# A change to a kernel

A Trainium2 kernel in Tile for eight cores. Each change is traced through the code before it is run; then its result is given, and at the end why.

## The inputs

From the reference program:

~~~python
kernel_name = 'mk_adaln_d1_jaxref_r8_442876'
~~~

The reference program's inputs, by name, type and shape, before any split over the cores:

~~~text
L0_attn_X: bfloat16 [4, 1024, 128]
L0_attn_Wq: bfloat16 [128, 128]
L0_attn_bq: bfloat16 [128]
L0_attn_Wk: bfloat16 [128, 128]
L0_attn_bk: bfloat16 [128]
L0_attn_Wv: bfloat16 [128, 128]
L0_attn_bv: bfloat16 [128]
L0_attn_Wo: bfloat16 [128, 128]
L0_attn_bo: bfloat16 [128]
L0_ffn_Wqkv: bfloat16 [6, 128, 3072]
L0_ffn_q_scale: bfloat16 [6, 64]
L0_ffn_k_scale: bfloat16 [6, 64]
L0_ffn_Wo: bfloat16 [6, 1024, 128]
L0_ffn_ln_g: bfloat16 [6, 128]
L0_ffn_ln_b: bfloat16 [6, 128]
L0_ffn_W1: bfloat16 [6, 128, 682]
L0_ffn_b1: bfloat16 [6, 682]
L0_ffn_W2: bfloat16 [6, 341, 128]
L0_ffn_b2: bfloat16 [6, 128]
L0_c: bfloat16 [4, 128]
L0_wmod: bfloat16 [128, 768]
~~~

## The kernel

This version passes the check below. Parts that the changes do not touch are left out, as marked.

~~~python
import numpy as np
import ml_dtypes
import concourse.bass as bass
from concourse import mybir
AF = mybir.ActivationFunctionType
ALU = mybir.AluOpType
bf = mybir.dt.bfloat16
f32 = mybir.dt.float32
T = 512
H = 34
W = H + T
NEG = -1e30
# ... lines 13 to 16 left out
def _tables():
    half = np.arange(0, 64, 2, dtype=np.float64)
    inv = 1.0 / 10000.0 ** (half / 64)
    base = (half + 0.4 * 64) / (1.4 * 64)
    t = np.arange(-H, T, dtype=np.float64)
    ang = inv[:, None] * t[None, :]
    sc = base[:, None] ** ((t[None, :] - 239.0) / 16.0)
    tabs = np.stack([np.cos(ang) * sc, np.sin(ang) * sc, np.cos(ang) / sc, np.sin(ang) / sc])
    tabs = np.tile(tabs, (1, 4, 1)).transpose(1, 0, 2)
    kk = (np.arange(128) % 64)[:, None]
    a = np.arange(96)[None, :]
    m = np.where((kk <= a) & (a <= kk + 32), 0.0, NEG)
    mask = m
    a = np.arange(33)[None, :]
# ... lines 31 to 49 stand in the diff
    b = ml_dtypes.bfloat16
# ... lines 51 to 57 stand in the diff
    nc = tc.nc
# ... lines 59 to 68 stand in the diff
    flag_d = nc.inline_tensor(flag_np, name="k_flag")
    X = ins["L0_attn_X"].rearrange("b s d -> (b s) d")
    with (
        tc.sbuf_pool(name="wts", bufs=1) as wp,
        tc.sbuf_pool(name="keep", bufs=1) as kp,
        tc.psum_pool(name="big", bufs=3) as big,
        tc.psum_pool(name="small", bufs=2) as small,
    ):
        def bigt(name):
            return big.tile([128, 2, 512], f32, name=name, tag="big")
        def smallt(name, shape=(128, 512), dt=f32):
            return small.tile(list(shape), dt, name=name, tag="small")
        A.preload_act_table_set(LN_SET)
        sp, gq = nc.sync, nc.gpsimd
        stream = tc.sbuf_pool(name="st2", bufs=2)
        s2 = stream.__enter__()
# ... lines 85 to 91 stand in the diff
        R = prep.tile([128, 128], bf, name="R")
        R2 = prep.tile([128, 128], bf, name="R2")
        c_b = prep.tile([128, 1], bf, name="c_b")
        ones32 = prep.tile([128, 32], bf, name="ones32")
        wpad = prep.tile([128, 2, 4, 4, 32], bf, name="wpad")
        V.memset(R[:], 0.0)
# ... lines 98 to 101 left out
        sp.dma_start(out=Xt[:, 0:4, :], in_=X[bass.ds(pid * 512, 512), :].rearrange("(p t) d -> p t d", t=4))
        nc.scalar.dma_start(out=cst[:, 0:128], in_=cst_d[:, 0:128])
        sp.dma_start(out=wmod[:], in_=ins["L0_wmod"][:, :])
        nc.scalar.dma_start(
            out=Xt[:, 4:8, :],
            in_=X[bass.ds((pid // 2) * 1024 + (1 - odd) * 512, 512), :].rearrange("(p t) d -> p t d", t=4),
        )
        for i, nm in ((1, "Wk"), (0, "Wq"), (2, "Wv"), (3, "Wo")):
            sp.dma_start(out=wat[:, i, :], in_=ins["L0_attn_" + nm][:, :])
        nc.scalar.dma_start(out=cst[:, 128:], in_=cst_d[:, 128:])
# ... lines 112 to 121 stand in the diff
            rows[name] = o
            o += n
            if n0 is None:
                return R[o - n : o, :]
            return R2[o - n - n0 : o - n0, :]
        b1 = ins["L0_ffn_b1"]
        for nm in ("bq", "bk"):
            src = ins["L0_attn_" + nm].rearrange("(u g e) -> u g e", u=4, g=4)
            gq.dma_start(out=put(nm, 4).rearrange("u (g e) -> u g e", g=4)[:, :, 0:8], in_=src)
        gq.dma_start(out=put("bo", 1), in_=ins["L0_attn_bo"].rearrange("(o d) -> o d", o=1))
        gq.dma_start(out=bv_row[:], in_=ins["L0_attn_bv"].rearrange("(o d) -> o d", o=1))
# ... lines 133 to 140 stand in the diff
        wo_all = wp.tile([128, 6, 8, 128], bf, name="wo_all")
        w1_all = wp.tile([128, 6, 682], bf, name="w1_all")
        w2_all = wp.tile([128, 6, 3, 128], bf, name="w2_all")
        wqk = []
        def load_wqk(l):
            t_ = wp.tile([128, 2048], bf, name="wstage", bufs=1)
            sp.dma_start(out=t_[:], in_=ins["L0_ffn_Wqkv"][l, :, 0:2048])
# ... lines 148 to 154 left out
        sp.dma_start(out=w1_all[:], in_=ins["L0_ffn_W1"].rearrange("l d f -> d l f"))
        load_wqk(0)
        sp.dma_start(out=wv_all[:], in_=ins["L0_ffn_Wqkv"][:, :, 2048:3072].rearrange("l d f -> d l f"))
        sp.dma_start(out=wo_all[:], in_=ins["L0_ffn_Wo"].rearrange("l (c p) d -> p l c d", p=128))
        for l in range(6):
            sp.dma_start(out=w2_all[:, l, 0:2, :], in_=ins["L0_ffn_W2"][l, 0:256, :].rearrange("(c p) d -> p c d", p=128))
        sp.dma_start(out=w2_all[0:85, :, 2, :], in_=ins["L0_ffn_W2"][:, 256:341, :].rearrange("l p d -> p l d"))
        sp.dma_start(out=put("lng", 6), in_=ins["L0_ffn_ln_g"][:, :])
        sp.dma_start(out=put("lnb", 6), in_=ins["L0_ffn_ln_b"][:, :])
        sp.dma_start(out=put("b2", 6), in_=ins["L0_ffn_b2"][:, :])
        for nm, src in (("qs", "L0_ffn_q_scale"), ("ks", "L0_ffn_k_scale")):
            for ab in range(2):
                dst = put(f"{nm}{ab}", 6)
                for g in range(4):
                    sp.dma_start(out=dst[:, 32 * g : 32 * g + 32], in_=ins[src][:, 32 * ab : 32 * ab + 32])
        for c in range(3):
            for nm, off in (("b1a", 0), ("b1g", 341)):
                n = min(128, 341 - c * 128)
                sp.dma_start(out=put(f"{nm}{c}", 6)[:, 0:n], in_=b1[:, off + c * 128 : off + c * 128 + n])
# ... lines 174 to 176 left out
        eps = kp.tile([128, 1], f32, name="eps")
# ... lines 178 to 182 left out
        def token_norm(m):
            ks = slice(4 * m, 4 * m + 4)
# ... lines 185 to 188 left out
            A.activation(rs[:, ks], mv[:, ks, 1], AF.Ln, bias=eps[:])
            A.activation(rs[:, ks], rs[:, ks], AF.Exp, scale=-0.5)
            for k in range(4 * m, 4 * m + 4):
                V.tensor_scalar(xn[:, k, :], Xt[:, k, :], mv[:, k, 0:1], rs[:, k : k + 1], op0=ALU.subtract, op1=ALU.mult)
        vec = kp.tile([128, nrows], f32, name="vec")
# ... lines 194 to 199 left out
        ones1 = kp.tile([1, 128], bf, name="ones1")
        V.memset(ones1[:], 1.0)
        nqs = kp.tile([128, 12], f32, name="nqs")
        def modulation(mp, c_col, wmod_, mod_):
            e_ = mp.tile([128, 1], f32, name="e_")
            A.activation(e_[:], c_col, AF.Exp, scale=-1.0)
# ... lines 206 to 217 left out
            V.tensor_reduce(mod_[:], ps[:], op=ALU.add, axis=mybir.AxisListType.X)
# ... lines 219 to 221 left out
            ab_ = mp.tile([128, 2], f32, name="ab")
# ... lines 223 to 228 left out
        mod = kp.tile([128, 6], f32, name="mod")
        gabo = kp.tile([128, 1], f32, name="gabo")
        modulation(prep, c_b[:], wmod, mod)
        token_norm(0)
        ps = smallt("ps_vec0", (128, 128), bf)
# ... lines 234 to 237 left out
        X1 = kp.tile([128, T], f32, name="X1res")
        rall = kp.tile([128, 6 * 64], f32, name="rall")
        rng_a = kp.tile([128, 2, 3, 2], f32, name="rng_a")
        with tc.sbuf_pool(name="att", bufs=1) as ap, tc.sbuf_pool(name="attp", bufs=4) as app:
# ... lines 242 to 270 left out
            def proj_k(u, m):
                ps = smallt("ps_k")
                PE.matmul(ps[:], wpad[:, 1, u].rearrange("d g e -> d (g e)"), hT[:, 512 * m : 512 * m + 512], start=True, stop=True)
                if u == m == 0:
                    A.activation(KT[:, u, 512 * m : 512 * m + 512], ps[:], AF.Identity, bias=vcol("bk", u))
# ... lines 276 to 288 left out
            def busy(ps, n, cols=512):
                for _ in range(n):
                    PE.matmul(ps, ident, cst[:, 0:cols], start=True, stop=True, skip_group_check=True)
            def scores(h, u, kp_):
                sc = [bigt("sca"), bigt("scb")]
                for kk in range(2):
                    kb = 2 * kp_ + kk
                    for g in range(4):
                        r0 = slice(32 * g, 32 * g + 8)
                        PE.matmul(
                            sc[g // 2][:, g % 2, 256 * kk : 256 * kk + 256],
                            KT[r0, u, 128 * kb : 128 * kb + 128], QT[r0, u, 256 * h : 256 * h + 256],
                            start=True, stop=True, tile_position=(32 * g, 0), skip_group_check=True,
                        )
                for i in range(2):
                    p_ = app.tile([128, 2, 512], bf, name="pm", bufs=6)
                    A.activation(p_[:], sc[i][:], AF.Exp, scale=1.0 / float(np.sqrt(8.0)))
                    pm[h, u, kp_, i] = p_
            def values(h, u, kp_):
                if kp_ == 0:
                    acc[h, u] = smallt("acc", (128, 2, 256))
                for kk in range(2):
                    kb = 2 * kp_ + kk
                    for what in range(2):
                        for g in range(4):
                            PE.matmul(
                                acc[h, u][32 * g : 32 * g + 32, what, :], ones32[:] if what else VA[:, kb, 4 * u + g, :],
                                pm[h, u, kp_, g // 2][:, g % 2, 256 * kk : 256 * kk + 256],
                                start=(kb == 0 and what == 0), stop=(kb == 7), tile_position=(0, 32 * g), skip_group_check=True,
                            )
# ... lines 319 to 328 left out
            xs = s2.tile([128, W], bf, name="xs")
# ... lines 330 to 341 left out
            def out_b(h):
# ... lines 343 to 348 left out
                else:
                    A.activation(sq0[:, hs], xc[:, hs], AF.Square)
            def out_c(h):
                hs = slice(256 * h, 256 * h + 256)
                ps = smallt("ps_var0", (128, 256))
                PE.matmul(ps[:], mean_w, sq0[:, hs], start=True, stop=True)
                A.activation(lv[:, hs], ps[:], AF.Ln, bias=eps[:])
                A.activation(lv[:, hs], lv[:, hs], AF.Exp, scale=-0.5)
# ... lines 357 to 365 left out
                else:
                    A.copy(xs[64:128, H + 257 : H + T], x[64:128, 256 : T - 1])
# ... lines 368 to 376 left out
            every = [kp.tile([128, 8, H], bf, name=f"every{i}") for i in range(2)]
# ... lines 378 to 383 left out
            vt = kp.tile([128, 8, 8, 66], bf, name="V0")
            vh = kp.tile([128, 8, 66], bf, name="VH0")
            flag64 = kp.tile([128, 64], bf, name="flag64")
            with tc.manual_schedule(engines={mybir.EngineType.PE, mybir.EngineType.Activation}):
# ... lines 388 to 392 left out
                scores(*steps[0])
                recs = {}
                for k, (h, u, k_) in enumerate(steps):
                    if k + 1 < 32:
                        scores(*steps[k + 1])
# ... lines 398 to 400 left out
                    values(h, u, k_)
# ... lines 402 to 416 left out
                    if k == 11:
# ... lines 418 to 420 left out
                        lnb_b = kp.tile([128, 6], bf, name="lnb_b")
# ... lines 422 to 457 left out
        with (
            tc.sbuf_pool(name="wk", bufs=3) as wk,
            tc.sbuf_pool(name="wk1", bufs=1) as w1p,
        ):
# ... lines 462 to 470 left out
            def layer(l, x, xs, ev):
# ... lines 472 to 478 left out
                sqs = {}
# ... lines 480 to 482 left out
                def unit(u, w):
                    ps = bigt("ps_qk")
                    busy(ps[:, 0, :], 1)
                    for ab in range(2):
                        PE.matmul(ps[:, ab, :], wview(w, u, ab), xm, start=True, stop=True)
                    e = Es[u, w] = wk.tile([128, 2, 512], bf, name="E", bufs=6)
                    A.copy(e[:], ps[:])
                def square(u, w):
                    e = Es[u, w]
                    sq = sqs[u, w] = wk.tile([128, 2, 512], bf, name="sq", bufs=4)
                    if u in (1, 3):
                        A.activation(sq[:], e[:], AF.Square)
                    else:
                        (V if u == 0 else G).tensor_tensor(sq[:], e[:], e[:], op=ALU.mult)
                t2p = {}
                def rope_pool(w):
                    t2 = t2p[w] = wk.tile([128, 2, 512], bf, name="t2p", bufs=2)
                    for ab in range(2):
                        G.tensor_tensor(t2[:, ab, :], Es[3, w][:, 1 - ab, :], TS[:, w, ab, H:W], op=ALU.mult)
                def rope(u, w):
                    e = Es.pop((u, w))
                    t1 = wk.tile([128, 2, 512], bf, name="t1", tag="t1", bufs=2)
# ... lines 505 to 507 left out
                    else:
                        t2 = wk.tile([128, 2, 512], bf, name="t2", bufs=2)
# ... lines 510 to 512 left out
                def vproj(j):
                    ps = smallt("ps_vj")
                    c0 = 1 if j < 0 else H + 64 * j
                    wv = wv_all[:, l].rearrange("d (a s f) -> d a s f", a=2, s=2)
                    for s in range(2):
                        PE.matmul(ps[64 * s : 64 * s + 64, :], xs[:, c0 : c0 + 64], wv[:, :, s, :], start=True, stop=True, tile_position=(0, 64 * s))
                    pv3 = ps[:].rearrange("p (h d) -> p h d", h=8)
                    if j < 0:
                        A.mul(vh[:, :, 0:64], pv3, flag[:])
# ... lines 522 to 552 stand in the diff
                        nbs = nbss.pop((pp, s))
                        for w in range(2):
                            d_ = dest(u, w)
                            V.tensor_tensor(d_, d_, nbs[:, w : w + 1, :].to_broadcast([128, 2, 512]), op=ALU.mult)
                EH = wk.tile([128, 2, 4, 2, 33], bf, name="EH", bufs=1)
                def halo_unit():
                    psh = bigt("psh")
                    for w in range(2):
                        for u in range(4):
                            for ab in range(2):
                                PE.matmul(psh[:, w, 33 * (2 * u + ab) : 33 * (2 * u + ab) + 33], wview(w, u, ab), xs[:, 1:H], start=True, stop=True)
                    A.copy(EH[:].rearrange("p w u a f -> p w (u a f)"), psh[:, :, 0:264])
                    sqh = wk.tile([128, 2, 4, 2, 33], bf, name="sqh", bufs=1)
# ... lines 566 to 591 stand in the diff
                        G.tensor_tensor(EH[:, :, :, ab, :], EH[:, :, :, ab, :], nbhs[:], op=ALU.mult)
                    t1h = wk.tile([128, 2, 4, 2, 33], bf, name="t1h", bufs=1)
                    t2h = wk.tile([128, 2, 4, 2, 33], bf, name="t2h", bufs=1)
                    for w in range(2):
                        f = slice(32, 33) if w == 0 else slice(0, 33)
                        n = 1 if w == 0 else 33
                        tf = slice(1 + f.start, 1 + f.stop)
                        for ab in range(2):
                            G.tensor_tensor(
                                t1h[:, w, :, ab, f], EH[:, w, :, ab, f], TC[:, w, ab : ab + 1, tf].to_broadcast([128, 4, n]), op=ALU.mult
                            )
                            G.tensor_tensor(
                                t2h[:, w, :, ab, f], EH[:, w, :, 1 - ab, f], TS[:, w, ab : ab + 1, tf].to_broadcast([128, 4, n]), op=ALU.mult
                            )
                        dst = Q[:, :, :, 31:32] if w == 0 else KH[:, :, :, 0:33]
                        G.tensor_tensor(dst, t1h[:, w, :, :, f], t2h[:, w, :, :, f], op=ALU.add)
                def scores(pp, i, nbusy):
                    sc = [bigt("sc0"), bigt("sc1")]
                    busy(sc[0][:, 0, :], nbusy)
                    for c in range(4):
                        for g in range(4):
                            r0 = slice(32 * g, 32 * g + 32)
                            PE.matmul(
                                sc[g // 2][32 * c : 32 * c + 32, g % 2, 0:384].rearrange("p (j q) -> p j q", j=4), ident[r0, r0],
                                (mask if c % 2 == g % 2 else mask_r)[r0, :].unsqueeze(1).to_broadcast([32, 4, 96]),
                                start=True, stop=False, tile_position=(32 * g, 32 * c), skip_group_check=True,
                            )
                    for jj in range(4):
                        j = 4 * i + jj
                        n = 96 if j < 7 else 64
                        for ab in range(2):
                            for s in range(2):
                                for g in range(4):
                                    r0 = slice(32 * g, 32 * g + 32)
                                    PE.matmul(
                                        sc[g // 2][64 * s : 64 * s + 64, g % 2, 96 * jj : 96 * jj + n],
                                        K[r0, 2 * pp + s, ab, 64 * j : 64 * j + 64],
                                        Q[r0, 2 * pp + s, ab, 32 + 64 * j : 32 + 64 * j + n],
                                        start=False, stop=True, tile_position=(32 * g, 64 * s), skip_group_check=True,
                                    )
                    for gp in range(2):
                        p = wk.tile([128, 2, 4, 96], bf, name="P", bufs=8)
                        A.activation(p[:].rearrange("p i j q -> p i (j q)"), sc[gp][:, :, 0:384], AF.Exp, scale=8.0)
                        P[pp, i, gp] = p
                def pblk(pp, g, j):
                    return P[pp, j // 4, g // 2][:, g % 2, j % 4, :]
                PH = wk.tile([128, 4, 2, 33], bf, name="PH", bufs=2)
                def halo_scores(pp):
                    sc = [bigt("sch0"), bigt("sch1")]
                    for g in range(4):
                        PE.matmul(sc[g // 2][:, g % 2, 0:33], ident, mask_h[:, 0:33], start=True, stop=False, skip_group_check=True)
                    for ab in range(2):
                        for s in range(2):
                            for g in range(4):
                                r0 = slice(32 * g, 32 * g + 32)
                                PE.matmul(
                                    sc[g // 2][64 * s : 64 * s + 33, g % 2, 0:33],
                                    KH[r0, 2 * pp + s, ab, 0:33], Q[r0, 2 * pp + s, ab, 31:64],
                                    start=False, stop=True, tile_position=(32 * g, 64 * s), skip_group_check=True,
                                )
                    for gp in range(2):
                        A.activation(PH[:, 2 * gp : 2 * gp + 2, pp, :], sc[gp][:, :, 0:33], AF.Exp, scale=8.0)
                attns = {}
                def values(t, pp):
                    if pp == 0:
                        attns[t] = wk.tile([128, 16, 64], bf, name="attn", tag="attn", bufs=4)
                    pv = bigt("pv")
                    def mm(s, out, lt, rh, pos, start=False):
                        PE.matmul(out, lt, rh, start=start, stop=True, tile_position=pos, skip_group_check=True)
                    for s in range(2):
                        hs = slice(64 * s, 64 * s + 64)
                        mm(s, pv[:, s, 260:261], ident[hs, :], cst[hs, 0:1], (64 * s, 0), True)
                    for j, dq, q0, q1 in ((2 * t, 0, 0, 96), (2 * t + 1, 64, 0, 64), (2 * t - 1, 0, 64, 96)):
                        for g in range(4):
                            hh = 4 * pp + g
                            for s in range(2):
                                hs = slice(64 * s, 64 * s + 64)
                                out = pv[dq : dq + q1 - q0, s, 65 * g : 65 * g + 65]
                                if j < 0:
                                    hs = slice(64 * s, 64 * s + 33)
                                    mm(s, out, PH[hs, g, pp, 1:33], vh[hs, hh, 0:65], (64 * s, 0))
                                else:
                                    mm(s, out, pblk(pp, g, j)[hs, q0:q1], vt[hs, j, hh, 0:65], (64 * s, dq))
                    pv4 = pv[:, :, 0:260].rearrange("p s (g d) -> p s g d", g=4)
                    b0 = 64 * l + 16 * t + 8 * pp
                    rec = rall[:, b0 : b0 + 8].rearrange("p (s g) -> p s g", s=2)
                    V.reciprocal(rec, pv4[:, :, :, 64])
                    V.tensor_tensor(
                        attns[t][:, 8 * pp : 8 * pp + 8, :].rearrange("p (s g) d -> p s g d", s=2),
                        pv4[:, :, :, 0:64], rec.unsqueeze(3).to_broadcast([128, 2, 4, 64]), op=ALU.mult,
                    )
                def flip(t, pp):
                    ps = smallt("ps_at", (128, 4, 128), bf)
                    at = attns[t][:].rearrange("p h d -> p (h d)")
                    for c in range(4):
                        PE.transpose(ps[:, c, :], at[:, 512 * pp + 128 * c : 512 * pp + 128 * c + 128], ident)
                    A.copy(attnT[:, 4 * pp : 4 * pp + 4, 128 * t : 128 * t + 128], ps[:])
                x1 = s2.tile([128, T], f32, name="x1", bufs=1)
                xs2 = s2.tile([128, T], bf, name="xs2", bufs=1)
                def query_m1():
                    nh = bigt("nh")
                    for k2 in (0, 4):
                        for pp in range(2):
                            for g in range(4):
                                for s in range(2):
                                    h0 = 64 * s
                                    col = 2 * pp + g // 2
                                    q0 = 64 * (g % 2)
                                    p1 = PH[h0 : h0 + 33, g, pp, 0:1]
                                    lt = vh[h0 : h0 + 33, 4 * pp + g, 0:64] if k2 == 0 else flag64[h0 : h0 + 33, :]
                                    PE.matmul(nh[q0 : q0 + 64, s, k2 + col : k2 + col + 1], lt, p1, start=True, stop=True, tile_position=(h0, q0), skip_group_check=True)
                    rh = wk.tile([128, 2, 4], f32, name="rh", bufs=1)
                    V.tensor_scalar(rh[:], nh[:, :, 4:8], 1e-30, None, op0=ALU.max)
                    V.reciprocal(rh[:], rh[:])
                    aTh = wk.tile([128, 4, 2], bf, name="aTh", bufs=1)
                    V.tensor_tensor(aTh[:].rearrange("p c s -> p s c"), nh[:, :, 0:4], rh[:], op=ALU.mult)
                    return aTh
                def wo_m1(aTh):
                    ps = smallt("ps_wh", (128, 1))
                    for c in range(8):
                        pp, s, gg = c // 4, (c // 2) % 2, c % 2
                        PE.matmul(ps[:], wo_all[:, l, c, :], aTh[:, 2 * pp + gg, s : s + 1], start=(c == 0), stop=(c == 7))
# ... lines 714 to 719 left out
                def wo_half(hf):
                    c0, c1 = 256 * hf, 256 * hf + 256
                    ps = smallt("ps_wo", (128, 256))
                    for c in range(4, 8):
                        PE.matmul(ps[:], wo_all[:, l, c, :], attnT[:, c, c0:c1], start=(c == 4), stop=(c == 7))
                    V.tensor_tensor(x1[:, c0:c1], ps[:], x1[:, c0:c1], op=ALU.add)
                    d1 = min(c1, T - 1)
                    A.copy(xs2[64:128, c0 + 1 : d1 + 1], x1[64:128, c0:d1])
                    V.tensor_copy(xs2[0:64, c0:c1], x1[0:64, c0:c1])
                xnew = s2.tile([128, T], f32, name="x")
                xsn = s2.tile([128, W], bf, name="xs") if l < 5 else None
                hn = wk.tile([128, T], bf, name="hn", tag="hn", bufs=1)
                lnsq = wk.tile([128, T], bf, name="lnsq", tag="lnsq", bufs=1)
                lnv = wk.tile([128, T], f32, name="lnv", tag="lnv", bufs=1)
                def ln(hf):
                    hs = slice(256 * hf, 256 * hf + 256)
                    ps = smallt("ps_xc", (128, 256))
                    PE.matmul(ps[:], center, xs2[:, hs], start=True, stop=True)
                    A.activation(lnsq[:, hs], ps[:], AF.Square)
                    pv_ = bigt("ps_var")
                    busy(pv_[:, 0, :], 2)
                    PE.matmul(pv_[:, 0, 0:256], mean_w, lnsq[:, hs], start=True, stop=True)
                    A.activation(lnv[:, hs], pv_[:, 0, 0:256], AF.Ln, bias=eps[:])
                    A.activation(lnv[:, hs], lnv[:, hs], AF.Exp, scale=-0.5)
                    V.tensor_tensor(hn[:, hs], ps[:], lnv[:, hs], op=ALU.mult)
                def ff_up(hn):
                    us, pss = [], []
                    for c in range(3):
                        n = min(128, 341 - 128 * c)
                        ps = bigt("ps_f")
                        busy(ps[:, 0, :], 4 if c == 0 else 0)
# ... lines 751 to 753 left out
                        gl = wk.tile([128, T], bf, name="gl", bufs=3)
                        A.activation(gl[0:n, :], ps[0:n, 1, :], AF.Gelu, bias=vcol(f"b1g{c}", l)[0:n])
                        uu = wk.tile([128, T], bf, name="uu", bufs=3)
# ... lines 757 to 759 left out
                def ff_down(us):
                    ps = smallt("ps_w2")
                    busy(ps[:], 2)
# ... lines 763 to 773 left out
                    if l < 5:
                        A.copy(xsn[64:128, H + 1 : H + T], xnew[64:128, 0 : T - 1])
# ... lines 776 to 778 left out
                with tc.manual_schedule(engines={E_.PE, E_.Activation, E_.DVE}):
                    unit(0, 0)
                    square(0, 0)
                    unit(0, 1)
                    square(0, 1)
                    unit(1, 0)
                    unit(1, 1)
# ... lines 786 to 797 stand in the diff
                    unit(3, 0)
                    rope_pool(0)
                    vproj(1)
                    spread(0, nn0, 2)
                    rope(1, 1)
                    unit(3, 1)
                    rope_pool(1)
                    square(3, 0)
                    square(3, 1)
                    scale(0)
                    vproj(2)
                    vproj(3)
                    scores(0, 0, 0)
# ... lines 811 to 845 stand in the diff
                    aTh = query_m1()
                    flip(0, 1)
                    values(3, 1)
                    wo_m1(aTh)
                    wo_half(0)
                    flip(3, 1)
# ... lines 852 to 856 left out
                    A.preload_act_table_set("gelu_and_others")
                    us = ff_up(hn)
                    if l < 5:
                        A.preload_act_table_set(LN_SET)
# ... lines 861 to 866 left out
            fin = wk.tile([128, 514], bf, name="fin", tag="attn", bufs=4)
            lo_, hi_ = float(2.0**-96), float(2.0**96)
            nr = 6 * 64
            ok = wk.tile([128, nr], f32, name="ok", tag="t1", bufs=2)
            V.tensor_scalar(ok[:], rall[:], lo_, None, op0=ALU.is_ge)
            V.scalar_tensor_tensor(ok[:], rall[:], hi_, ok[:], op0=ALU.is_le, op1=ALU.mult)
            okr = kp.tile([128, 2], f32, name="okr")
# ... lines 874 to 876 left out
            V.tensor_reduce(okr[:, 0:1], ok[:], op=ALU.min, axis=mybir.AxisListType.X)
            oka = kp.tile([128, 2, 3, 2], f32, name="oka")
            V.tensor_scalar(oka[:, :, :, 0:1], rng_a[:, :, :, 0:1], hi_, None, op0=ALU.is_le)
            V.tensor_scalar(oka[:, :, :, 1:2], rng_a[:, :, :, 1:2], lo_, None, op0=ALU.is_ge)
            V.tensor_reduce(okr[:, 1:2], oka[:], op=ALU.min, axis=mybir.AxisListType.XYZ)
            V.tensor_scalar(okr[:], okr[:], -1.0, 1.0, op0=ALU.mult, op1=ALU.add)
            V.tensor_tensor(fin[:, 512:514], okr[:], okr[:], op=ALU.max)
            y = wk.tile([128, T], bf, name="y", tag="attn", bufs=4)
# ... lines 885 to 890 left out
            allv = w1p.tile([128, 8, 514], bf, name="allv", tag="attnT")
            with tc.collective(replica_groups=GROUPS, shared_outs=[allv[:]], sems=1) as cc:
                cc.remote_dma_broadcast_einops(allv[:], fin[:], remote_sem=cc.sems[0], repeat="R p f -> S p R f")
                cc.wait_inc(cc.sems[0], 16, acquire=[allv[:]])
            nc.sync.dma_start(
# ... lines 896 to 902 stand in the diff
            V.tensor_scalar(bad_i[:], bad_f[:], 0.0, None, op0=ALU.is_gt)
        stream.__exit__(None, None, None)
        bad = nc.values_load(bad_i[0:1, 0:1], min_val=0, max_val=1)
        def ln_cols(pool, src, n, out_f32):
            xb = pool.tile([128, n], bf, name="ln_xb")
            V.tensor_copy(xb[:], src)
            pm_ = smallt("ln_mean", (128, n))
            PE.matmul(pm_[:], mean_w, xb[:], start=True, stop=True)
            V.tensor_tensor(out_f32, src, pm_[:], op=ALU.subtract)
            sq_ = pool.tile([128, n], bf, name="ln_sq")
            A.activation(sq_[:], out_f32, AF.Square)
            pv_ = smallt("ln_var", (128, n))
            PE.matmul(pv_[:], mean_w, sq_[:], start=True, stop=True)
            r_ = pool.tile([128, n], f32, name="ln_r")
            A.activation(r_[:], pv_[:], AF.Ln, bias=eps[:])
            A.activation(r_[:], r_[:], AF.Exp, scale=-0.5)
            V.tensor_tensor(out_f32, out_f32, r_[:], op=ALU.mult)
        def softmax_rows(pool, s_, n, scale, h, width):
            m_ = pool.tile([128, 1], f32, name="m_")
            V.tensor_reduce(m_[:], s_, op=ALU.max, axis=mybir.AxisListType.XY if n > 1 else mybir.AxisListType.X)
            V.tensor_scalar(m_[:], m_[:], -scale, None, op0=ALU.mult)
            p_ = pool.tile([128, width], bf, name="p_")
            A.activation(p_[:].rearrange("q (n k) -> q n k", n=n) if n > 1 else p_[:], s_, AF.Exp, bias=m_[:], scale=scale)
            return p_
        def again():
            with tc.sbuf_pool(name="again", bufs=1) as r1, tc.sbuf_pool(name="again2", bufs=2) as r2:
                slow = r1.tile([128, 448], bf, name="slow")
                sp.dma_start(out=slow[:], in_=slow_d[:, :])
                same = slow[:, 320:448]
                wat_ = r1.tile([128, 4, 128], bf, name="wat_")
                for i, nm in enumerate(("Wq", "Wk", "Wv", "Wo")):
                    sp.dma_start(out=wat_[:, i, :], in_=ins["L0_attn_" + nm][:, :])
                wmod_ = r1.tile([128, 768], bf, name="wmod_")
                sp.dma_start(out=wmod_[:], in_=ins["L0_wmod"][:, :])
                bvr = r1.tile([1, 128], bf, name="bvr")
                sp.dma_start(out=bvr[:], in_=ins["L0_attn_bv"].rearrange("(o d) -> o d", o=1))
# ... lines 939 to 986 left out
                with tc.For_i(0, 4, 1) as b:
                    sp.dma_start(out=c_b[:], in_=ins["L0_c"][bass.ds(b, 1), :].rearrange("o d -> d o"))
                    V.tensor_copy(c_f[:], c_b[:])
                    modulation(r1, c_f[:], wmod_, mod_)
                    sp.dma_start(out=Xt_[:], in_=X[bass.ds(b * 1024, 1024), :].rearrange("(k p) d -> p k d", p=128))
# ... lines 992 to 995 left out
                    for m in range(2):
                        cs = slice(512 * m, 512 * m + 512)
# ... lines 998 to 1000 left out
                    for m in range(2):
                        cs = slice(512 * m, 512 * m + 512)
# ... lines 1003 to 1012 left out
                    with tc.For_i(0, 8, 1) as t:
                        qb = r2.tile([128, 4, 128], bf, name="qb")
                        V.tensor_copy(qb[:], QT_[:, :, bass.ds(t * 128, 128)])
                        for u in range(4):
                            for g in range(4):
                                r0 = slice(32 * g, 32 * g + 8)
                                s_ = bigt("s_")
                                for m in range(2):
                                    PE.matmul(
                                        s_[:, m, :], qb[r0, u, :], KT_[r0, u, 512 * m : 512 * m + 512],
                                        start=True, stop=True, tile_position=(32 * g, 0),
                                    )
                                p_ = softmax_rows(r2, s_[:], 2, 1.0 / float(np.sqrt(8.0)), 4 * u + g, 1024)
# ... lines 1026 to 1047 left out
                    for m in range(2):
                        cs = slice(512 * m, 512 * m + 512)
# ... lines 1050 to 1054 left out
                    with tc.For_i(0, 6, 1) as l:
                        sp.dma_start(out=wst[:], in_=ins["L0_ffn_Wqkv"][bass.ds(l, 1), :, 0:2048].rearrange("o d f -> (o d) f"))
# ... lines 1057 to 1072 left out
                        for w, nm in ((0, "qs"), (1, "ks")):
                            c0 = H + 160
                            for ab in range(2):
                                i = ix[f"{nm}{ab}"]
                                V.tensor_scalar(tc_[:, w, ab, :], tabs[:, 2 * w, c0 : c0 + 160], lc[:, i : i + 1], None, op0=ALU.mult)
# ... lines 1078 to 1080 left out
                        with tc.For_i(0, 8, 1) as t:
# ... lines 1082 to 1120 left out
                            for u in range(4):
                                for g in range(4):
                                    hd = 4 * u + g
                                    r0 = slice(32 * g, 32 * g + 32)
# ... lines 1125 to 1198 left out
~~~

## The check

Each version is built for the chip and then run in the instruction-level simulator with its race detector on. The run must end, and the outputs must be finite and agree with the reference within bounds. A version can fail by a data race, a semaphore race, a deadlock, NaN or inf, wrong values, a read of memory that it has not written, or a refusal by the build. The simulator fills memory that was never written with NaN and refuses most reads of bytes that still belong to an earlier tile. Tile gives a tile its slot at its first write; tiles of one tag take their slots in the order in which the code first writes them, while other ready work may be reordered; a deadlock over slots is found when the kernel is built. The race detector takes semaphore waits and drains, with what follows from them, as order. Queue order serves between TensorE's matmuls and transposes, except in the row-tile case below; on another engine it does not order a compute instruction's write after an earlier compute instruction's read, whatever the distance. It also counts as data races, when nothing orders them, two engines on one PSUM bank and 32-partition quadrant, reads included; two matmuls from different row tiles of one tiling mode into one bank and quadrant; and two Pool instructions in which different Q7 cores both read or both write the same 16 partitions, the cores being counted from each operand's start partition. A wait on an engine's compute instruction covers its earlier compute instructions. Most reads of SBUF or PSUM bytes last written under another tensor's name are refused, padding included.

## Change 1, to the kernel above

~~~diff
--- before.py
+++ after.py
@@ -31,19 +31,15 @@
     m = np.where((kk < 33) & (kk - 32 <= a) & (a <= kk), 0.0, NEG)
     mask_h = np.tile(m, (1, 2))
     grp = np.arange(128) // 32
-    sel = np.zeros((128, 4, 16))
-    for w in range(2):
-        for s in range(2):
-            for g in range(4):
-                sel[grp == g, w * 2 + s, w * 8 + s * 4 + g] = 1.0
+    sel = np.zeros((128, 32))
+    sel[np.arange(128), grp] = 1.0
+    selb = np.zeros((128, 128))
+    for c in range(4):
+        for g in range(4):
+            selb[32 * c + g, grp == g] = 1.0
     cst = np.concatenate(
-        [np.eye(128), mask, mask_h, sel.reshape(128, 64), np.full((128, 128), 1.0 / 128), np.eye(128) - 1.0 / 128, np.roll(mask, 32, axis=0)], axis=1
+        [np.eye(128), mask, mask_h, sel, np.full((128, 128), 1.0 / 128), np.eye(128) - 1.0 / 128, np.roll(mask, 32, axis=0), selb], axis=1
     )
-    selb = np.zeros((16, 4, 128))
-    for w in range(2):
-        for s in range(2):
-            for g in range(4):
-                selb[w * 8 + s * 4 + g, w * 2 + s, grp == g] = 1.0
     q, k = np.arange(128)[:, None], np.arange(160)[None, :]
     ok = (q <= k) & (k <= q + 32)
     slow = np.concatenate([np.where(ok & (k >= 32), 0.0, NEG), np.where(ok, 0.0, NEG), 1.0 * (grp[:, None] == grp[None, :])], axis=1)
@@ -51,7 +47,6 @@
     return (
         np.ascontiguousarray(tabs.astype(b)),
         np.ascontiguousarray(cst.astype(b)),
-        np.ascontiguousarray(selb.reshape(16, 512).astype(b)),
         np.ascontiguousarray(slow.astype(b)),
     )
 def kernel(tc, ins, outs):
@@ -59,10 +54,9 @@
     V, A, G, PE = nc.vector, nc.scalar, nc.gpsimd, nc.tensor
     pid = nc.partition_id()
     odd = pid % 2
-    tabs_np, cst_np, selb_np, slow_np = _tables()
+    tabs_np, cst_np, slow_np = _tables()
     tabs_d = nc.inline_tensor(tabs_np, name="k_tabs")
     cst_d = nc.inline_tensor(cst_np, name="k_cst")
-    selb_d = nc.inline_tensor(selb_np, name="k_selb")
     slow_d = nc.inline_tensor(slow_np, name="k_slow")
     flag_np = np.zeros((8, 128), np.float32)
     flag_np[1::2] = 1.0
@@ -85,7 +79,7 @@
         early = tc.sbuf_pool(name="early", bufs=1)
         prep = early.__enter__()
         Xt = prep.tile([128, 8, 128], bf, name="Xt")
-        cst = kp.tile([128, 128 + 96 + 66 + 64 + 256 + 96], bf, name="cst")
+        cst = kp.tile([128, 128 + 96 + 66 + 32 + 256 + 96 + 128], bf, name="cst")
         wat = prep.tile([128, 4, 128], bf, name="wat")
         wmod = prep.tile([128, 768], bf, name="wmod")
         bv_row = prep.tile([1, 128], bf, name="bv_row")
@@ -112,10 +106,11 @@
         ident = cst[:, 0:128]
         mask = cst[:, 128:224]
         mask_h = cst[:, 224:290]
-        sel = cst[:, 290:354].rearrange("p (k m) -> p k m", k=4)
-        mean_w = cst[:, 354:482]
-        center = cst[:, 482:610]
-        mask_r = cst[:, 610:706]
+        sel = cst[:, 290:322]
+        mean_w = cst[:, 322:450]
+        center = cst[:, 450:578]
+        mask_r = cst[:, 578:674]
+        selb = cst[:, 674:802]
         rows, o, n0 = {}, 0, None
         def put(name, n):
             nonlocal o
@@ -133,8 +128,6 @@
         n0 = o
         tabs = kp.tile([128, 4, W], bf, name="tabs")
         sp.dma_start(out=tabs[:], in_=tabs_d[:, :, :])
-        selb = kp.tile([16, 4, 128], bf, name="selb")
-        sp.dma_start(out=selb[:], in_=selb_d[:, :].rearrange("k (w m) -> k w m", w=4))
         flag = kp.tile([128, 1], f32, name="flag")
         gq.dma_start(out=flag[:], in_=flag_d[bass.ds(pid, 1), :].rearrange("o p -> p o"))
         wv_all = wp.tile([128, 6, 1024], bf, name="wv_all")
@@ -522,31 +515,34 @@
                     else:
                         A.copy(vt[:, j, :, 0:64], pv3)
                 def norms(pp):
-                    ssp = smallt("ssp", (16, 512))
-                    for s in range(2):
+                    ssp = smallt("ssp")
+                    for ab in range(2):
                         for w in range(2):
-                            for ab in range(2):
+                            for s in range(2):
+                                c0 = 32 * (2 * w + s)
                                 PE.matmul(
-                                    ssp[:], sel[:, 2 * w + s, :], sqs[2 * pp + s, w][:, ab, :],
-                                    start=(s == 0 and w == 0 and ab == 0), stop=(s == 1 and w == 1 and ab == 1),
+                                    ssp[c0 : c0 + 32, :], sel, sqs[2 * pp + s, w][:, ab, :],
+                                    start=(ab == 0), stop=(ab == 1), tile_position=(0, c0), skip_group_check=True,
                                 )
                     return ssp
                 def norms2(ssp):
-                    mx = wk.tile([16, 512], f32, name="mx", bufs=1)
+                    mx = wk.tile([128, 512], f32, name="mx", bufs=1)
                     V.tensor_scalar(mx[:], ssp[:], 1e-24, None, op0=ALU.max)
                     A.activation(mx[:], mx[:], AF.Ln, scale=float(2.0**32))
-                    nn = wk.tile([16, 512], bf, name="nn", bufs=2)
+                    nn = wk.tile([128, 512], bf, name="nn", bufs=2)
                     A.activation(nn[:], mx[:], AF.Exp, scale=-0.5)
                     return nn
                 nbss = {}
                 def spread(pp, nn, nbusy):
+                    nbt = [bigt("nb0"), bigt("nb1")]
+                    busy(nbt[0][:, 0, :], nbusy)
                     for s in range(2):
-                        nb = bigt("nb")
-                        busy(nb[:, 0, :], nbusy)
                         for w in range(2):
-                            PE.matmul(nb[:, w, :], selb[:, 2 * w + s, :], nn[:], start=True, stop=True)
+                            r0 = slice(64 * w + 32 * s, 64 * w + 32 * s + 32)
+                            PE.matmul(nbt[s][:, w, :], selb[r0, :], nn[r0, :], start=True, stop=True, tile_position=(r0.start, 0))
+                    for s in range(2):
                         nbs = nbss[pp, s] = wk.tile([128, 2, 512], bf, name="nbs", bufs=3)
-                        A.mul(nbs[:], nb[:], float(2.0**16))
+                        A.mul(nbs[:], nbt[s][:], float(2.0**16))
                 def scale(pp):
                     for s in range(2):
                         u = 2 * pp + s
@@ -566,26 +562,28 @@
                     G.tensor_tensor(sqh[:], EH[:], EH[:], op=ALU.mult)
                     return sqh
                 def halo_norm(sqh):
-                    ssh = smallt("ssh", (16, 2, 33))
+                    ssh = smallt("ssh", (128, 2, 33))
                     for pp in range(2):
-                        for s in range(2):
+                        for ab in range(2):
                             for w in range(2):
-                                for ab in range(2):
+                                for s in range(2):
+                                    c0 = 32 * (2 * w + s)
                                     PE.matmul(
-                                        ssh[:, pp, :], sel[:, 2 * w + s, :], sqh[:, w, 2 * pp + s, ab, :],
-                                        start=(s == 0 and w == 0 and ab == 0), stop=(s == 1 and w == 1 and ab == 1),
+                                        ssh[c0 : c0 + 32, pp, :], sel, sqh[:, w, 2 * pp + s, ab, :],
+                                        start=(ab == 0), stop=(ab == 1), tile_position=(0, c0), skip_group_check=True,
                                     )
-                    mxh = wk.tile([16, 2, 33], f32, name="mxh", bufs=1)
+                    mxh = wk.tile([128, 2, 33], f32, name="mxh", bufs=1)
                     V.tensor_scalar(mxh[:], ssh[:], 1e-24, None, op0=ALU.max)
                     A.activation(mxh[:], mxh[:], AF.Ln, scale=float(2.0**32))
-                    nnh = wk.tile([16, 2, 33], bf, name="nnh", bufs=1)
+                    nnh = wk.tile([128, 2, 33], bf, name="nnh", bufs=1)
                     A.activation(nnh[:], mxh[:], AF.Exp, scale=-0.5)
                     return nnh
                 def halo_scale(nnh):
                     nbh = smallt("nbh", (128, 2, 4, 33))
                     for w in range(2):
                         for u in range(4):
-                            PE.matmul(nbh[:, w, u, :], selb[:, 2 * w + u % 2, :], nnh[:, u // 2, :], start=True, stop=True)
+                            r0 = slice(64 * w + 32 * (u % 2), 64 * w + 32 * (u % 2) + 32)
+                            PE.matmul(nbh[:, w, u, :], selb[r0, :], nnh[r0, u // 2, :], start=True, stop=True, tile_position=(r0.start, 0))
                     nbhs = wk.tile([128, 2, 4, 33], bf, name="nbhs", bufs=1)
                     A.mul(nbhs[:], nbh[:], float(2.0**16))
                     for ab in range(2):
@@ -786,12 +784,12 @@
                     rope(0, 0)
                     square(1, 0)
                     unit(2, 0)
-                    square(2, 0)
                     square(1, 1)
                     unit(2, 1)
-                    square(2, 1)
                     rope(0, 1)
                     ss0 = norms(0)
+                    square(2, 0)
+                    square(2, 1)
                     sqh = halo_unit()
                     nn0 = norms2(ss0)
                     rope(1, 0)
@@ -811,35 +809,35 @@
                     rope(2, 0)
                     ss1 = norms(1)
                     scores(0, 1, 0)
+                    vproj(4)
                     rope(2, 1)
                     nn1 = norms2(ss1)
+                    vproj(5)
                     rope(3, 0)
                     nnh = halo_norm(sqh)
-                    vproj(4)
+                    spread(1, nn1, 0)
                     halo_scale(nnh)
                     rope(3, 1)
                     values(1, 0)
-                    spread(1, nn1, 0)
-                    vproj(5)
+                    vproj(6)
                     scale(1)
+                    vproj(7)
                     values(2, 0)
-                    vproj(6)
-                    vproj(7)
+                    scores(1, 0, 0)
+                    values(3, 0)
+                    scores(1, 1, 0)
+                    vproj(0)
+                    vproj(-1)
                     flip(1, 0)
                     halo_scores(0)
-                    values(3, 0)
-                    vproj(0)
-                    vproj(-1)
                     flip(2, 0)
-                    scores(1, 0, 0)
+                    halo_scores(1)
+                    flip(3, 0)
                     values(0, 0)
-                    scores(1, 1, 0)
-                    flip(3, 0)
-                    halo_scores(1)
+                    values(1, 1)
                     flip(0, 0)
-                    values(1, 1)
+                    values(2, 1)
                     wo_first()
-                    values(2, 1)
                     flip(1, 1)
                     values(0, 1)
                     flip(2, 1)
@@ -896,7 +894,7 @@
                 out=outs[0].rearrange("b s d -> (b s) d").rearrange("(r p t) d -> p r (t d)", r=8, p=128), in_=allv[:, :, 0:512]
             )
             ps = smallt("ps_bad", (1, 8, 2))
-            PE.matmul(ps[:], cst[:, 354:355], allv[:, :, 512:514], start=True, stop=True)
+            PE.matmul(ps[:], cst[:, 322:323], allv[:, :, 512:514], start=True, stop=True)
             bad_f = kp.tile([1, 1], f32, name="bad_f")
             V.tensor_reduce(bad_f[:], ps[:], op=ALU.max, axis=mybir.AxisListType.XY)
             bad_i = kp.tile([1, 1], mybir.dt.int32, name="bad_i")
~~~

### Trace

1. The diff in order, without judgement.
 - `_tables`: `sel` becomes [128, 32], `selb` becomes [128, 128] and joins `cst`; the separate `selb_np`, `k_selb` and the [16, 4, 128] tile with its DMA go.
 - `cst`: widths and column views shift (sel 290, mean_w 322, center 450, mask_r 578, selb 674).
 - `norms`/`norms2`: `ssp`, `mx`, `nn` go from 16 to 128 partitions, with column tiles (0, c0).
 - `spread`: two `big` tiles at once, row tiles of 32.
 - `halo_norm`/`halo_scale`: the same scheme on `small` tiles `ssh` and `nbh`.
 - Layer schedule: `square(2, *)` after `norms(0)`; vproj, spread, scores, values and flips are reordered.
 - `ps_bad` reads `cst[:, 322:323]`.

2. Do the `cst` offsets agree? 128 + 96 + 66 = 290; + 32 = 322; + 128 = 450; + 128 = 578; + 96 = 674; + 128 = 802. The tile width 128 + 96 + 66 + 32 + 256 + 96 + 128 is 802. The concatenation order is eye, mask, mask_h, sel, 1/128, center, rolled mask, selb, matching the views. Column 322 is the first 1/128 column, as 354 was. `cst[:, 128:]` is still loaded in one DMA, which covers selb. The tile grows 192 B per partition and the old selb of 1024 B goes, so space shrinks. `mx` and `nn` keep their bytes per partition.

3. Do the norms land where selb reads them? `sel[p, grp] = 1`, so output row c0 + g with c0 = 32*(2w+s) holds the sum over group g. `selb[32c + g, grp == g] = 1` with r0 = 64w + 32s = 32c reads that row back and spreads it to group g. Rows c0 + 4 to c0 + 31 get zero sums, are clamped to 1e-24, and Ln and Exp give about 1/sqrt(4.29e9 * 1e-24) = 1.5e7. That is finite and multiplied by the zero rows of selb. All 128 rows of `ssp` are written: four quadrants of 32. The values agree and no NaN arises.

4. `norms` in PSUM: `ssp` is one bank, four 32-column tiles at `tile_position=(0, c0)`, each with all 128 rows, so there is a single row tile. Could the interleaved groups clear one another? The Trainium skill's PSUM page says that `first_mm` clears the bank on the quadrants that the matmul writes; here each (w, s) owns one quadrant. start at ab = 0 and stop at ab = 1 are therefore separate per quadrant. In `halo_norm` pp = 0 finishes in every quadrant before pp = 1 starts; clearing bits leaves the pp = 0 data, which is not added to again. Both are sound.

5. Slots of `sq` (4). Writing order is now (0,0), (0,1), (1,0), (1,1), then `norms(0)`, then (2,0), (2,1). The new ab-outer loop needs all four squares at once; four slots hold them exactly. (2,0) and (2,1) wait for norms(0)'s matmuls, already issued ahead; (3,0) and (3,1) take the other two slots before `norms(1)`. No cycle.

6. `spread`: a `big` tile [128, 2, 512] f32 is 4 KiB, two banks, with w picking the bank. s=0,w=0: row 0, nb0 bank 0. s=0,w=1: row 64, nb0 bank 1. s=1,w=0: row 32, nb1 bank 0. s=1,w=1: row 96, nb1 bank 1. Four row tiles, four banks. `busy` with nbusy = 2 writes nb0 bank 0 through the whole array before row tile 0; that is another tiling mode, and queue order serves. Two of three big slots are held; `A.mul` frees each. `nbs` has 3 slots: spread(1) takes the third, then the one that `scale(0)` on Vector releases, and scale(0) stands earlier. This place holds.

7. `halo_scale`: `nbh = smallt("nbh", (128, 2, 4, 33))` is 2*4*33*4 = 1056 B per partition, inside one 2 KiB bank. Formerly each matmul had K = 16 at start partition 0, a single row tile. Now `r0 = slice(64 * w + 32 * (u % 2), ...)` with `tile_position=(r0.start, 0)`. By hand:
 - w=0,u=0: row 0, bytes 0 to 131, partitions 0–127.
 - w=0,u=1: row 32, bytes 132 to 263, partitions 0–127.
 - w=0,u=2: row 0; u=3: row 32.
 - w=1,u=0: row 64; w=1,u=1: row 96; last, u=3: row 96, bytes 924 to 1055.
 All eight are 32-row by 128-column tiles, one tiling mode, and all write four quadrants of the same bank. Does disjoint column space rescue them? The Trainium skill's PSUM page says that different row tiles may not access one bank at the same time, and that two such writes into one bank × quadrant raise the collision, at disjoint addresses too as the rule goes by bank × quadrant. N is 33, well above the small sizes.

8. Does something order them? u=0 and u=1 are neighbours on TensorE, with no other engine's instruction between them. Between two TensorE instructions Tile emits queue order only, which is enough except across row tiles. Both read `nnh` and `cst`, ready before the first, so the wait is on the first only and nothing separates the second from it. The tensor engine page has tiles of differing row groups run concurrently, starts about 4 ns apart. Compare the layer's `scores`, which puts row group g in bank `sc[g // 2][:, g % 2]`, and `values`, where row 64*s goes to bank s: each row tile has its own bank there. `nbh` has none, so this is a conflict on every schedule.

9. Remaining reorder. values(1,0) reads vt blocks 2, 3, 1: vproj 1–3 earlier. values(2,0) reads 4, 5, 3: vproj(4), (5) earlier. values(3,0) reads 6, 7, 5: vproj(6), (7) earlier. values(0,0) reads 0, 1 and the halo: vproj(0), vproj(-1), halo_scores(0) earlier. scores(1, *) follow scale(1); P has 8 slots for 8 tiles. values(*, 1) follow halo_scores(1). All four flips with pp = 0 precede `wo_first`. Some of the schedule and rope bodies are left out, and nothing rests on them.

10. Small slots: ssp of norms(1) in one, vproj(4) in the other; vproj(5) waits for the first of them to free, by vproj(4)'s copy or by norms2's maximum on Vector, both issued before it, the maximum needing only norms(1). No cycle shows.

11. Weighing: the values, slots and offsets close. The one fault is `halo_scale`'s row tiles 0, 32, 64, 96 in the single bank of `nbh`, unordered in the first layer already. Numbers would likely agree in a sequential simulation, so the forecast is that the race detector reports a PSUM conflict between these matmuls.

Verdict before the run: it fails with a data race (chance of passing: 5 in 100).

### Result

The version failed with a data race.

~~~text
concourse.bass_interp.WorkerRaceCondition: Worker process crashed during simulation: 1 (exit code 1), 2 (exit code 1), 3 (exit code 1), 4 (exit code 1), 5 (exit code 1), 6 (exit code 1), 7 (exit code 1), 8 (exit code 1)
Worker 1 raised bass_rust.PsumBankConflict: PSUM bank conflict (core 0): PE WRITE(nbh_1942) and the earlier PE WRITE(nbh_1942) both use PSUM bank 7, partitions 0-31, and nothing orders them: the earlier instruction is PE instruction #2248 and engine PE is only synchronized with PE instructions through #2238. PSUM collision: two Tensor Engine matmuls from different row tiles (stationary operands at SBUF partitions 0 and 32, tiling mode 32x128) write the same PSUM bank quadrant (partitions 0-127 and 0-127) without ordering. The PE array runs different row tiles of one tiling mode concurrently; o [cut]
Prior Instruction I-1943 :  PE Matmult wait:S[Activation_88]>=106 out=[dt.float32@nbh_1942_set:[[264, 128], [1, 33]]] in=[dt.bfloat16@nnh_1930_set:[[66, 32], [1, 33]], dt.bfloat16@cst_121_set+674:[[802, 32], [1, 128]]] start_tensor_calc=True stop_tensor_calc=True tile_size=(32, 128) tile_position=(0, 0) ldweights=False  layer=timed_kernel
Current Instruction I-1944 :  PE Matmult out=[dt.float32@nbh_1942_set+33:[[264, 128], [1, 33]]] in=[dt.bfloat16@nnh_1930_set+2112:[[66, 32], [1, 33]], dt.bfloat16@cst_121_set+26338:[[802, 32], [1, 128]]] start_tensor_calc=True stop_tensor_calc=True tile_size=(32, 128) tile_position=(32, 0) ldweights=False  layer=timed_kernel
Prior Instruction Traceback:
File "kernel.py", line 864, in kernel
x, xs, ev = layer(l, x, xs, ev)
File "kernel.py", line 819, in layer
halo_scale(nnh)
File "kernel.py", line 586, in halo_scale
PE.matmul(nbh[:, w, u, :], selb[r0, :], nnh[r0, u // 2, :], start=True, stop=True, tile_position=(r0.s
~~~

## Trying a fix

Steps 7 and 8 found it: I-1943 and I-1944, row tiles 0 and 32, both write `nbh_1942` in bank 7, unordered. Each row tile needs its own bank. Both `small` slots give only two; two `big` tiles give four, as in `spread`. Other printed places separate them.

~~~diff
--- before.py
+++ after.py
@@ -580,11 +580,14 @@
                     return nnh
                 def halo_scale(nnh):
-                    nbh = smallt("nbh", (128, 2, 4, 33))
+                    nbh = [bigt("nbh0"), bigt("nbh1")]
                     for w in range(2):
                         for u in range(4):
                             r0 = slice(64 * w + 32 * (u % 2), 64 * w + 32 * (u % 2) + 32)
-                            PE.matmul(nbh[:, w, u, :], selb[r0, :], nnh[r0, u // 2, :], start=True, stop=True, tile_position=(r0.start, 0))
+                            q0 = 33 * (u // 2)
+                            PE.matmul(nbh[u % 2][:, w, q0 : q0 + 33], selb[r0, :], nnh[r0, u // 2, :], start=True, stop=True, tile_position=(r0.start, 0))
                     nbhs = wk.tile([128, 2, 4, 33], bf, name="nbhs", bufs=1)
-                    A.mul(nbhs[:], nbh[:], float(2.0**16))
+                    nbv = nbhs[:].rearrange("p w (q s) f -> p w q s f", s=2)
+                    for s in range(2):
+                        A.mul(nbv[:, :, :, s, :], nbh[s][:, :, 0:66].rearrange("p w (q f) -> p w q f", q=2), float(2.0**16))
                     for ab in range(2):
                         G.tensor_tensor(EH[:, :, :, ab, :], EH[:, :, :, ab, :], nbhs[:], op=ALU.mult)
~~~

Rows 0 and 64 get the two banks of `nbh0`, rows 32 and 96 those of `nbh1`, so no bank is shared. PSUM space is unchanged. Two of three `big` slots are held, but the scalings of `spread(1, nn1, 0)` and `nbh` precede later needs, so no deadlock is expected. Each scaling reads only the 66 written columns per bank. The remaining risks are its three free dimensions and a fault later in the reordered layer, which the first stop hid. Chance of passing: 83 in 100.

The patched version passed the check.

The patched version passes, in the simulator and not on a chip. The patch cures the fault: each of the four row tiles now writes a bank of its own, so their matmuls need no order among themselves. It gives up the single `small` bank and the single scaling: `halo_scale` now holds two of the three `big` slots and needs two `A.mul`. The run also accepts their three free dimensions and the reordered schedule.

## Why change 1 failed

The rule, from the Trainium skill's PSUM page: different row tiles of one tiling mode may not write one bank and quadrant unordered, and disjoint columns do not help. Before the change, the 16-row operands from partition 0 made a single row tile, for which queue order was enough. The hazard is real on the chip too: the page records error 1004 for such writes at four or more fp32 columns.

The trace in hindsight. The forecast was right, and steps 7 and 8 decided it. The recounts hold: 1056 bytes, last matmul at bytes 924 to 1055, `cst` 802 wide. The patched version keeps the rest of the change, so its pass settles for the simulator what steps 2 to 6, 9 and 10 weighed: offsets, column tiles of `norms`, the four `sq` slots, `spread` and the new order of the schedule. Step 9 left part of the schedule and the rope bodies unseen and rested nothing on them.

To carry over. When a change splits a matmul's contraction into row tiles, check for each output tile that no two different row tiles of one tiling mode write the same PSUM bank and quadrant without a wait or an explicit drain between them, since disjoint columns and TensorE queue order do not protect it.
